# A change to a kernel

A Trainium2 kernel in Tile for eight cores. Each change is traced through the code before it is run; then its result is given, and at the end why.

## The inputs

From the reference program:

~~~python
kernel_name = 'mk_macaron_d1_jaxref_r8_a8f6b9'
_drawn_inputs = setup_float32
def setup_float32(seed: int=0):
    np.random.seed(seed)
    _w = jnp.asarray
    def _L0_attn_setup():
        import jax, jax.numpy as jnp
        import numpy as np
        B, L = (2, 512)
        D_MODEL, D_INNER, D_STATE, D_CONV, DT_RANK = (128, 256, 16, 4, 64)
        EPS = 1e-05
        key = jax.random.key(0)
        ks = jax.random.split(key, 8)
        s = lambda k, shape, scale=0.02: jax.random.normal(k, shape, jnp.float32) * scale
        A_init = jnp.tile(jnp.arange(1, D_STATE + 1, dtype=jnp.float32), (D_INNER, 1))
        return {'x': jax.random.normal(ks[0], (B, L, D_MODEL), jnp.float32), 'W_in': s(ks[1], (D_MODEL, 2 * D_INNER)), 'conv_w': s(ks[2], (D_INNER, D_CONV), 0.2), 'conv_b': jnp.zeros((D_INNER,), jnp.float32), 'W_x': s(ks[3], (D_INNER, DT_RANK + 2 * D_STATE)), 'W_dt': s(ks[4], (DT_RANK, D_INNER), 0.1), 'b_dt': jnp.full((D_INNER,), -4.6, jnp.float32), 'A_log': jnp.log(A_init), 'D_skip': jnp.ones((D_INNER,), jnp.float32), 'W_out': s(ks[5], (D_INNER, D_MODEL)), 'ln_g': jnp.ones((D_MODEL,), jnp.float32), 'ln_b': jnp.zeros((D_MODEL,), jnp.float32)}
    _L0_attn_in = _L0_attn_setup()
    def _L0_ffn_setup():
        import jax, jax.numpy as jnp
        import numpy as np
        B, S, DIM, FFN, E = (4, 256, 128, 512, 8)
        key = jax.random.key(0)
        k0, k1, k2, k3 = jax.random.split(key, 4)
        scale = 0.02
        return {'hidden_states': jax.random.normal(k0, (B, S, DIM), jnp.float32), 'router_w': jax.random.normal(k1, (DIM, E), jnp.float32) * scale, 'router_b': jnp.zeros((E,), jnp.float32), 'w1': jax.random.normal(k2, (E, DIM, 2 * FFN), jnp.float32) * scale, 'w2': jax.random.normal(k3, (E, FFN, DIM), jnp.float32) * scale}
    _L0_ffn_in = _L0_ffn_setup()
    _d = {'L0_attn_x': _L0_attn_in['x'], 'L0_attn_W_in': _L0_attn_in['W_in'], 'L0_attn_conv_w': _L0_attn_in['conv_w'], 'L0_attn_conv_b': _L0_attn_in['conv_b'], 'L0_attn_W_x': _L0_attn_in['W_x'], 'L0_attn_W_dt': _L0_attn_in['W_dt'], 'L0_attn_b_dt': _L0_attn_in['b_dt'], 'L0_attn_A_log': _L0_attn_in['A_log'], 'L0_attn_D_skip': _L0_attn_in['D_skip'], 'L0_attn_W_out': _L0_attn_in['W_out'], 'L0_attn_ln_g': _L0_attn_in['ln_g'], 'L0_attn_ln_b': _L0_attn_in['ln_b'], 'L0_ffn_router_w': _L0_ffn_in['router_w'], 'L0_ffn_router_b': _L0_ffn_in['router_b'], 'L0_ffn_w1': _L0_ffn_in['w1'], 'L0_ffn_w2': _L0_ffn_in['w2']}
    _x0 = _d['L0_attn_x']
    _d['L0_attn_x'] = jax.random.normal(jax.random.fold_in(jax.random.key(0), 1), (2, 1024, 128), dtype=_x0.dtype)
    del _x0
    return _d
def setup_float32(seed=0):
    import zlib
    import numpy as np
    out = dict(_drawn_inputs(seed))
    spreads = {'L0_attn_conv_b': (0.0, 0.1),
     'L0_attn_b_dt': (-4.599999904632568, 0.6),
     'L0_attn_D_skip': (1.0, 0.2),
     'L0_attn_ln_g': (1.0, 0.2),
     'L0_attn_ln_b': (0.0, 0.1),
     'L0_ffn_router_b': (0.0, 0.8)}
    factors = {'L0_attn_W_x': 8.0,
     'L0_attn_W_dt': 8.0,
     'L0_attn_A_log': 8.0,
     'L0_ffn_router_w': 8.0,
     'L0_ffn_w1': 8.0,
     'L0_ffn_w2': 8.0}
    for name, (base, spread) in spreads.items():
        noise = np.random.default_rng([zlib.crc32(name.encode()), seed]).standard_normal(out[name].shape)
        drawn = base * np.exp(spread * noise) if base else spread * noise
        out[name] = jnp.asarray(drawn.astype(out[name].dtype))
    for name, factor in factors.items():
        out[name] = (out[name] * factor).astype(out[name].dtype)
    return out
def setup_inputs():
    return {k: jnp.asarray(v).astype(jnp.bfloat16) for k, v in setup_float32(0).items()}
~~~

## The kernel

This version passes the check below.

~~~python
import concourse.bass as bass
from concourse import mybir
from concourse.libnrt import (
    PhysicalAddress,
    get_dma_mask_from_physical,
    logical_to_physical_core_id,
)
from concourse.kernels.custom_comms.operand import DstId, remote_transfer
F32 = mybir.dt.float32
F16 = mybir.dt.float16
BF = mybir.dt.bfloat16
U32 = mybir.dt.uint32
I32 = mybir.dt.int32
ACTF = mybir.ActivationFunctionType
ALU = mybir.AluOpType
POOL = mybir.EngineType.Pool
PEE = mybir.EngineType.PE
P = 128
T = 256
NE = 8
S = 16
SH = 8
BL = 64
NOV = 3
NB = NE + NOV
SLOTS = NB * BL
NG = NE // 2 + NOV
ENG = 16
MINE = 1024
RM = 12582912.0
ACTE = mybir.EngineType.Activation
DVEE = mybir.EngineType.DVE
def input_shard_spec():
    return {
        "L0_attn_x": ("core_a", ("core_b", "hbm"), None),
        "L0_attn_A_log": (("core_b", "hbm"), None),
        "L0_attn_W_dt": (None, ("core_b", "hbm")),
        "L0_attn_b_dt": (("core_b", "hbm"),),
    }
def phys_of(arm, rank):
    base = arm.logical - arm.logical % 8
    return logical_to_physical_core_id(base + rank, arm.node_id_4, trn_type="TRN2")
def engines(ps, pds, per):
    taken, out = 0, []
    for pd in pds:
        free = get_dma_mask_from_physical(ps, pd) & ~taken
        mine = [e for e in range(ENG) if free >> e & 1][:per]
        assert len(mine) == per
        m = sum(1 << e for e in mine)
        taken |= m
        out.append(m)
    return out
def send(tcc, arm, moves, sem, per):
    ps = arm.pa.phys
    pds = [phys_of(arm, r) for r, _, _ in moves]
    masks = engines(ps, pds, per)
    tr = []
    for (r, src, dst), pd, m in zip(moves, pds, masks):
        pa = PhysicalAddress.from_phys(pd)
        tr.append(
            remote_transfer(
                dst_ids=[DstId(rid=pa.rid, pnc=pa.pnc)],
                dma_engine_mask=m,
                remote_sem=sem.sem,
                src=src,
                dst=dst,
            )
        )
    tcc.remote_dma_fused(tr)
def kernel(tc, ins, outs):
    nc = tc.nc
    with (
        tc.tile_pool(name="sb", bufs=1) as sb,
        tc.tile_pool(name="rot", bufs=3) as rot,
        tc.tile_pool(name="dr", bufs=1, space=bass.MemoryType.DRAM) as dr,
        tc.manual_schedule(engines={ACTE, POOL, PEE, DVEE}),
    ):
        build(tc, nc, ins, outs, sb, rot, dr)
def build(tc, nc, ins, outs, sb, rot, dr):
    V, A, G, PE, SP = nc.vector, nc.scalar, nc.gpsimd, nc.tensor, nc.sync
    full = lambda t: t[tuple(slice(None) for _ in t.shape)]
    g = lambda k: full(ins["L0_attn_" + k])
    r = lambda k: full(ins["L0_ffn_" + k])
    out = full(outs[0])
    def st(name, shape, dt=F16):
        return sb.tile(shape, dt, name=name)
    def psum(name):
        return tc.tile_pool(name=name, bufs=1, space=bass.MemoryType.PSUM)
    def mm(o, l, x, a=True, z=True):
        PE.matmul(o, lhsT=l, rhs=x, start=a, stop=z)
    LNEXP = "natural_log_exp_and_others"
    x_sb = st("x_sb", [P, 2, P], BF)
    SP.dma_start(out=x_sb[:], in_=g("x")[0].rearrange("(p j) d -> p j d", j=2))
    rw = st("rw", [P, NE], BF)
    A.dma_start(out=rw[:], in_=r("router_w"))
    rb = st("rb", [P, NE], BF)
    SP.dma_start(out=rb[:], in_=r("router_b").partition_broadcast(P))
    A.preload_act_table_set(LNEXP)
    w1 = st("w1", [P, NE, 1024], BF)
    w2 = st("w2", [P, NE, 4, P], BF)
    for e in range(0, NE, 2):
        SP.dma_start(out=w1[:, e:e + 2, :], in_=r("w1")[e:e + 2].rearrange("e p f -> p e f"))
    for e in range(0, NE, 2):
        SP.dma_start(out=w2[:, e:e + 2], in_=r("w2")[e:e + 2].rearrange("e (p k) d -> p e k d", k=4))
    w_in = st("w_in", [P, 512], BF)
    SP.dma_start(out=w_in[:], in_=g("W_in"))
    cw = st("cw", [P, 256, 4], BF)
    SP.dma_start(out=cw[:], in_=g("conv_w").partition_broadcast(P))
    w_x = st("w_x", [P, 2, 96], BF)
    SP.dma_start(out=w_x[:], in_=g("W_x").rearrange("(h p) c -> p h c", p=P))
    w_dt = st("w_dt", [64, 2, 64], BF)
    SP.dma_start(out=w_dt[:], in_=g("W_dt").unsqueeze(1).to_broadcast([64, 2, 64]))
    a_log = st("a_log", [P, SH], BF)
    for hf in range(2):
        SP.dma_start(out=a_log[hf * 64:(hf + 1) * 64, :], in_=g("A_log")[:, hf * SH:(hf + 1) * SH])
    w_out = st("w_out", [P, 2, P], BF)
    SP.dma_start(out=w_out[:], in_=g("W_out").rearrange("(h p) c -> p h c", p=P))
    vecs = st("vecs", [2, 3, P], BF)
    for i, k in enumerate(("conv_b", "D_skip")):
        SP.dma_start(out=vecs[:, i, :], in_=g(k).rearrange("(h p) -> h p", p=P))
    for hf in range(2):
        SP.dma_start(out=vecs[0:1, 2, hf * 64:(hf + 1) * 64], in_=g("b_dt").unsqueeze(0))
    ln_g = st("ln_g", [P, P], BF)
    SP.dma_start(out=ln_g[:], in_=g("ln_g").partition_broadcast(P))
    ln_b = st("ln_b", [P, P], BF)
    SP.dma_start(out=ln_b[:], in_=g("ln_b").partition_broadcast(P))
    imprecise = dict(allow_small_or_imprecise_dtypes=True)
    ones16 = st("ones16", [P, P])
    V.memset(ones16[:], 1.0)
    fill = st("fill", [P, 256])
    V.memset(fill[:], 0.0)
    eps = st("eps", [P, 1], F32)
    V.memset(eps[:], 1e-5)
    nrm8 = st("nrm8", [P, NE], F32)
    V.memset(nrm8[:], -RM)
    id16 = st("id16", [P, P])
    G.affine_select(out=id16[:], in_=ones16[:], pattern=[[-1, P]], compare_op=ALU.is_equal,
                    fill=0.0, base=0, channel_multiplier=1)
    dconst = st("dconst", [P, NE], F32)
    G.iota(dconst[:], pattern=[[-BL, NE]], base=NE * BL - BL, channel_multiplier=0, **imprecise)
    V.tensor_scalar(dconst[:], dconst[:], BL * RM, None, ALU.add)
    U16 = st("U16", [P, P])
    G.affine_select(out=U16[:], in_=ones16[:], pattern=[[1, P]], compare_op=ALU.is_gt,
                    fill=0.0, base=0, channel_multiplier=-1)
    G.affine_select(out=U16[:], in_=U16[:], pattern=[[1, P]], compare_op=ALU.not_equal,
                    fill=float(-MINE), base=0, channel_multiplier=-1)
    iota8 = st("iota8", [P, NE], U32)
    G.iota(iota8[:], pattern=[[1, NE]], base=0, channel_multiplier=0)
    e64 = st("e64", [P, 2, NE])
    G.iota(e64[:, 0, :], pattern=[[BL, NE]], base=MINE, channel_multiplier=0, **imprecise)
    G.memset(e64[:, 1, :], -BL / 2)
    G.affine_select(out=e64[:], in_=e64[:], pattern=[[0, 2], [0, NE]], compare_op=ALU.is_equal,
                    fill=0.0, base=0, channel_multiplier=1)
    iotaB = st("iotaB", [P, BL])
    G.iota(iotaB[:], pattern=[[1, BL]], base=-MINE, channel_multiplier=0, **imprecise)
    iotaO = st("iotaO", [P, NOV * BL])
    G.iota(iotaO[:], pattern=[[1, NOV * BL]], base=NE * BL, channel_multiplier=0, **imprecise)
    iota3 = st("iota3", [1, NOV], F32)
    G.iota(iota3[:], pattern=[[1, NOV]], base=0, channel_multiplier=0, **imprecise)
    slotp = st("slotp", [P, NG], F32)
    G.iota(slotp[:, 0:4], pattern=[[P, 4]], base=0, channel_multiplier=1, **imprecise)
    G.iota(slotp[:, 4:NG], pattern=[[BL, NOV]], base=NE * BL, channel_multiplier=1, **imprecise)
    ysb = st("ysb", [P, NG, P])
    V.memset(ysb[:, 4:NG, :], 0.0)
    rcs = st("rcs", [P, 1, NE], F32)
    halo = st("halo", [2, 2, 2, P])
    xcA = st("xcA", [64, 4, T])
    drA = st("drA", [64, 4, T])
    BA = st("BA", [P, 4, 2, S])
    CA = dr.tile([S, 4, T], F16, name="CA")
    Y = st("Y", [P, 2, T])
    fin = st("fin", [P, 8, 2, P], BF)
    V.memset(halo[:], 0.0)
    G.memset(fin[:], 0.0)
    def warm(n, tile_):
        for _ in range(n):
            mm(tile_[:, 0:256], ones16[:], fill[:])
    def rstd(mv, tag, sd=False):
        rs = rot.tile([P, 2, 2], F32, name="rs" + tag)
        A.activation(rs[:, 0, :], mv[:, :, 1], ACTF.Ln, bias=eps[:])
        if sd:
            A.activation(rs[:, 1, :], rs[:, 0, :], ACTF.Exp, scale=0.5)
        A.activation(rs[:, 0, :], rs[:, 0, :], ACTF.Exp, scale=-0.5)
        return rs[:, 0, :], rs[:, 1, :]
    def stats(src, tag, mid=(None, None)):
        sb_ = rot.tile([P, 2, 6], F32, name="st" + tag)
        mv = rot.tile([P, 2, 2], F32, name="mv" + tag)
        for j in range(2):
            V.bn_stats(sb_[:, j, :], src(j))
            if mid[j]:
                mid[j]()
        for j in range(2):
            V.bn_aggr(mv[:, j, :], sb_[:, j, :])
        return mv
    def ffn(*args, **kw):
        with psum("psf") as ps:
            ffn_body(ps, *args, **kw)
    def ffn_body(ps, parts, src, res, dst, tag, xdt, mid=(None, None)):
        def bank():
            return ps.tile([P, 512], F32, name="q" + tag, bufs=6)
        def acc():
            return ps.tile([P, 512], F32, name="acc" + tag, bufs=2)
        first = tag == "1"
        np_ = len(parts)
        xT = rot.tile([P, np_, T], xdt, name="xT" + tag, bufs=1)
        pts = [bank() for _ in parts]
        warm(9 if first else 8, pts[0])
        if first:
            pr = acc()
            mm(pr[:, 0:NE], ones16[:], rw[:])
        mv = stats(src, "f", mid)
        for part, pt in zip(parts, pts):
            for j in range(2):
                mm(pt[:, j * P:(j + 1) * P], part[:, j, :], id16[:])
        for i in range(np_ - 1):
            A.copy(xT[:, i, :], pts[i][:, 0:T])
        rs, sd = rstd(mv, "f", True)
        if first:
            V.tensor_copy(rcs[:, 0, :], pr[:, 0:NE])
        kk = rot.tile([P, 2, NE], F32, name="kk")
        kb = rot.tile([P, 2, NE], F32, name="kb")
        V.tensor_tensor(out=kk[:], in0=rcs[:].to_broadcast([P, 2, NE]), in1=mv[:, :, 0:1].to_broadcast([P, 2, NE]), op=ALU.mult)
        V.tensor_copy(xT[:, np_ - 1, :], pts[-1][:, 0:T])
        V.tensor_tensor(out=kb[:], in0=rb[:].unsqueeze(1).to_broadcast([P, 2, NE]), in1=sd.unsqueeze(2).to_broadcast([P, 2, NE]), op=ALU.mult)
        V.tensor_tensor(out=kk[:], in0=kb[:], in1=kk[:], op=ALU.subtract)
        xn = rot.tile([P, 2, P], F16, name="xn")
        for j in range(2):
            G.tensor_scalar(xn[:, j, :], src(j), mv[:, j, 0:1], rs[:, j:j + 1], ALU.subtract, ALU.mult)
        pl = acc()
        warm(5 if first else 3, pl)
        for j in range(2):
            for i in range(np_):
                mm(pl[:, j * NE:(j + 1) * NE], xT[:, i, j * P:(j + 1) * P], rw[:], i == 0, i == np_ - 1)
        lg = rot.tile([P, 2, NE], F32, name="lg")
        V.tensor_tensor(out=lg[:], in0=pl[:, 0:2 * NE].rearrange("p (j e) -> p j e", j=2), in1=kk[:], op=ALU.add)
        mx = rot.tile([P, 2, 8], F32, name="mx")
        mi = rot.tile([P, 2, 8], U32, name="mi")
        oh = rot.tile([P, 2, NE], F16, name="oh")
        for j in range(2):
            V.max(mx[:, j, :], lg[:, j, :])
        for j in range(2):
            V.max_index(mi[:, j, :], mx[:, j, :], lg[:, j, :])
        nmx = rot.tile([P, 2], F32, name="nmx")
        V.scalar_tensor_tensor(out=nmx[:], in0=mx[:, :, 0], scalar=-1.0, in1=rs, op0=ALU.mult, op1=ALU.mult)
        ex = rot.tile([P, 2, NE], F32, name="ex")
        sm = rot.tile([P, 2], F32, name="sm")
        mp = rot.tile([P, 2], F32, name="mp")
        def weight(j):
            A.activation(ex[:, j, :], lg[:, j, :], ACTF.Exp, bias=nmx[:, j:j + 1], scale=rs[:, j:j + 1], accum_out=sm[:, j:j + 1])
        weight(0)
        V.tensor_tensor(out=oh[:], in0=iota8[:].unsqueeze(1).to_broadcast([P, 2, NE]),
                        in1=mi[:, :, 0:1].to_broadcast([P, 2, NE]), op=ALU.is_equal)
        pr_ = bank()
        pk = acc()
        cs = pr_[:, 0:2 * NE].rearrange("p (j e) -> p j e", j=2)
        cq = pk[:, 2 * NE:4 * NE].rearrange("p (j e) -> p j e", j=2)
        cnt = pk[:, 4 * NE:5 * NE]
        warm(5, pk)
        mm(cs[:, 0, :], U16[:], oh[:, 0, :])
        mm(cs[:, 1, :], ones16[:], oh[:, 0, :], True, False)
        mm(cs[:, 1, :], U16[:], oh[:, 1, :], False, True)
        csS = rot.tile([P, 2, 4], F32, name="csS")
        A.copy(csS[:], cs[:, :, 4:8])
        weight(1)
        A.preload_act_table_set("silu_and_others")
        mm(cnt, ones16[:], e64[:, 1, :], True, False)
        mm(cnt, ones16[:], oh[:, 0, :], False, False)
        mm(cnt, ones16[:], oh[:, 1, :], False, True)
        for j in range(2):
            mm(cq[:, j, :], ones16[:], e64[:, 0, :], True, False)
            if j:
                mm(cq[:, j, :], ones16[:], oh[:, 0, :], False, False)
            mm(cq[:, j, :], U16[:], oh[:, j, :], False, True)
        OH = rot.tile([P, 2, SLOTS], F16, name="OH", bufs=1)
        def pick(j, e0=0, e1=4):
            V.tensor_tensor(out=OH[:, j, e0 * BL:e1 * BL].rearrange("p (e r) -> p e r", r=BL),
                            in0=cs[:, j, e0:e1].unsqueeze(2).to_broadcast([P, e1 - e0, BL]),
                            in1=iotaB[:].unsqueeze(1).to_broadcast([P, e1 - e0, BL]), op=ALU.is_equal)
        for e in range(4, NE - 1):
            for j in range(2):
                G.tensor_scalar(OH[:, j, e * BL:(e + 1) * BL], iotaB[:], csS[:, j, e - 4:e - 3], None, ALU.is_equal)
        def gather(t, lo, hi):
            for j in range(2):
                mm(t[:, 0:hi - lo], xn[:, j, :], OH[:, j, lo:hi], j == 0, j == 1)
        ov = rot.tile([P, NE], F32, name="ov")
        inc = rot.tile([P, NE], F32, name="inc")
        dd = rot.tile([P, NE], F32, name="dd")
        gq = rot.tile([P, 2, NE], F32, name="gq")
        pos = rot.tile([P, 2], F32, name="pos")
        p16 = rot.tile([P, 2], F16, name="p16")
        eq = rot.tile([1, NOV, NE], F32, name="eq")
        ef = rot.tile([1, NOV], F32, name="ef")
        ei = rot.tile([1, NOV], I32, name="ei")
        xs = rot.tile([P, SLOTS], F16, name="xs", bufs=1)
        ga, gb, go = bank(), bank(), bank()
        warm(4, ga)
        pick(0)
        V.tensor_scalar(ov[:], cnt, (1.0 - 1e-3) / BL, RM, ALU.mult, ALU.add)
        pick(1)
        gather(ga, 0, 256)
        warm(2, go)
        V.tensor_tensor_scan(out=inc[:], data0=nrm8[:], data1=ov[:], initial=0.0, op0=ALU.add, op1=ALU.add)
        V.scalar_tensor_tensor(out=dd[:], in0=ov[:], scalar=float(-BL), in1=dconst[:], op0=ALU.mult, op1=ALU.add)
        V.tensor_tensor(out=eq[:], in0=inc[0:1, :].unsqueeze(1).to_broadcast([1, NOV, NE]),
                        in1=iota3[:].unsqueeze(2).to_broadcast([1, NOV, NE]), op=ALU.is_le)
        V.scalar_tensor_tensor(out=dd[:], in0=inc[:], scalar=float(BL), in1=dd[:], op0=ALU.mult, op1=ALU.add)
        V.tensor_copy(xs[:, 0:256], ga[:, 0:256])
        V.scalar_tensor_tensor(out=gq[:], in0=cs, scalar=float(BL - MINE), in1=dd[:].unsqueeze(1).to_broadcast([P, 2, NE]),
                               op0=ALU.is_ge, op1=ALU.mult)
        V.reduce_sum(ef[:], eq[:], axis=mybir.AxisListType.X)
        V.tensor_tensor(out=gq[:], in0=cq, in1=gq[:], op=ALU.add)
        V.tensor_scalar(ei[:], ef[:], float(NE - 1), None, ALU.min)
        V.tensor_tensor(out=gq[:], in0=gq[:], in1=oh[:], op=ALU.mult)
        pick(0, 7, 8)
        V.reduce_sum(pos[:], gq[:], axis=mybir.AxisListType.X)
        pick(1, 7, 8)
        for j in range(2):
            V.tensor_scalar(OH[:, j, 512:], iotaO[:], pos[:, j:j + 1], None, ALU.is_equal)
        OT = rot.tile([P, NG, T], F16, name="OT", bufs=1)
        posb = rot.tile([P, T], F16, name="posb")
        def back():
            ppb = acc()
            for j in range(2):
                mm(ppb[:, j * P:(j + 1) * P], p16[:, j:j + 1].to_broadcast([P, P]), id16[:])
            A.copy(posb[:], ppb[:, 0:T])
            for q in (0, 1, 2, 4, 5):
                G.tensor_scalar(OT[:, q, :], posb[:], slotp[:, q:q + 1], None, ALU.is_equal)
        ev = []
        def w1_of(b, half, k):
            if b < NE:
                w = w1[:, b, half * 512:(half + 1) * 512]
            else:
                w = w1[:, bass.ds(ev[b - NE], 1), half * 512:(half + 1) * 512].rearrange("p a f -> p (a f)")
            return w.rearrange("p (m k) -> p k m", k=4)[:, k, :]
        def w2_of(b, k):
            if b < NE:
                return w2[:, b, k, :]
            return w2[:, bass.ds(ev[b - NE], 1), k, :].rearrange("p a d -> p (a d)")
        hh = rot.tile([P, NB, 4, BL], F16, name="hh", bufs=1)
        def up(step):
            qs = [bank(), bank()]
            n = len(step) * 256
            for half in range(2):
                for i, b in enumerate(step):
                    for k in range(4):
                        c = (4 * i + k) * BL
                        yield lambda c=c, b=b, half=half, k=k: mm(
                            qs[half][:, c:c + BL], w1_of(b, half, k), xs[:, b * BL:(b + 1) * BL])
            def evac():
                sa = rot.tile([P, 512], F16, name="sa")
                A.activation(sa[:, 0:n], qs[0][:, 0:n], ACTF.Silu)
                b0 = step[0]
                V.tensor_tensor(out=hh[:, b0:b0 + len(step)].rearrange("p b k t -> p (b k t)"), in0=qs[1][:, 0:n],
                                in1=sa[:, 0:n], op=ALU.mult)
            yield evac
        def run(gen):
            for f in gen:
                f()
        def mix(main, side, every):
            n = 0
            for f in main:
                f()
                n += 1
                if n % every == 0:
                    f2 = next(side, None)
                    if f2 is not None:
                        f2()
        def chain(*steps):
            for s_ in steps:
                yield from up(s_)
        side = chain((8, 9), (10,))
        run(up((0, 1)))
        A.copy(p16[:], pos[:])
        *s23, e23 = up((2, 3))
        run((f for f in s23))
        gather(gb, 256, 512)
        A.copy(xs[:, 256:512], gb[:, 0:256])
        gather(go, 512, SLOTS)
        V.tensor_copy(xs[:, 512:], go[:, 0:NOV * BL])
        e23()
        back()
        _, vals = nc.values_load_multi_w_load_instructions(
            ei[:], engines=[PEE], min_val=0, max_val=NE - 1,
            skip_runtime_bounds_check_because="clamped to 0..7 above")
        ev.extend(vals)
        mix(up((4, 5)), side, 2)
        mix(up((6, 7)), side, 2)
        run(side)
        for q in (6, 3):
            V.tensor_scalar(OT[:, q, :], posb[:], slotp[:, q:q + 1], None, ALU.is_equal)
        ya, yb, yc, yd_, ye = acc(), bank(), bank(), acc(), bank()
        def down(blocks):
            for b in blocks:
                if b < 4:
                    o = ya[BL * (b % 2):BL * (b % 2) + BL, b // 2 * P:b // 2 * P + P]
                elif b < NE:
                    o = (yb if b < 6 else yc)[BL * (b % 2):BL * (b % 2) + BL, 0:P]
                elif b < NE + 2:
                    o = yd_[0:BL, (b - NE) * P:(b - NE + 1) * P]
                else:
                    o = ye[0:BL, 0:P]
                for k in range(4):
                    yield lambda b=b, k=k, o=o: mm(o, hh[:, b, k, :], w2_of(b, k), k == 0, k == 3)
        run(down((0, 1, 2, 3)))
        A.copy(ysb[:, 0:2, :].rearrange("p a b -> p (a b)"), ya[:, 0:256])
        side = down((8, 9, 10))
        mix(down((4, 5, 6, 7)), side, 1)
        run(side)
        A.copy(ysb[:, 2, :], yb[:, 0:P])
        V.reciprocal(mp[:], sm[:])
        V.tensor_scalar(mp[:], mp[:], 0.5, None, ALU.mult)
        V.tensor_copy(ysb[0:BL, 4:6, :].rearrange("p a b -> p (a b)"), yd_[0:BL, 0:2 * P])
        A.copy(ysb[0:BL, 6, :], ye[0:BL, 0:P])
        A.preload_act_table_set(LNEXP)
        V.tensor_copy(ysb[:, 3, :], yc[:, 0:P])
        py = [bank(), bank()]
        order = (0, 1, 2, 4, 5, 6, 3)
        for j in range(2):
            for q in order:
                mm(py[j][:, 0:P], OT[:, q, j * P:(j + 1) * P], ysb[:, q, :], q == order[0], q == order[-1])
        for j in range(2):
            V.scalar_tensor_tensor(out=dst(j), in0=py[j][:, 0:P], scalar=mp[:, j:j + 1], in1=res(j),
                                   op0=ALU.mult, op1=ALU.add)
    def mixer(ps):
        def bb():
            return ps.tile([P, 1024], F32, name="bb", bufs=3)
        def acc():
            return ps.tile([P, 512], F32, name="acc", bufs=2)
        pv = acc()
        for i in range(2):
            mm(pv[:, 2 * i:2 * i + 2], vecs[:, i, :], id16[0:2, 0:2])
        mm(pv[:, 4:5], vecs[0:1, 2, :], id16[0:1, 0:1])
        cols = st("cols", [P, 5], F32)
        Wk = st("Wk", [P, 4, 256])
        for k in (3, 2, 1, 0):
            G.tensor_tensor(out=Wk[:, k, :], in0=w_in[:, 0:256], in1=cw[:, :, k], op=ALU.mult)
        I2 = st("I2", [P, 64])
        G.tensor_tensor(out=I2[:], in0=id16[:, 0:64], in1=id16[:, 64:128], op=ALU.add)
        Aneg = st("Aneg", [P, SH], F32)
        xn2 = st("xn2", [P, 2, P])
        mvb = stats(lambda j: x1[:, j, :], "b")
        V.tensor_copy(cols[:], pv[:, 0:5])
        rsb, _ = rstd(mvb, "b")
        A.activation(Aneg[:], a_log[:], ACTF.Exp)
        A.preload_act_table_set("silu_and_others")
        for j in (1, 0):
            V.tensor_scalar(xn2[:, j, :], x1[:, j, :], mvb[:, j, 0:1], rsb[:, j:j + 1], ALU.subtract, ALU.mult)
        for arm in tc.SwitchCoreId([POOL], n=256):
            rank = arm.logical % 8
            slot = 0 if (rank % 4) != 3 else 1
            send(tcc, arm, [((rank & 4) + ((rank + 1) & 3), xn2[P - 2:P, :, :], halo[:, slot, :, :])], s_halo, 8)
        G.tensor_scalar(Aneg[:], Aneg[:], -1.0, None, ALU.mult)
        tcc.wait_inc(s_halo, 8, acquire=[halo[:]])
        x1b = st("x1b", [P, 2, P], F32)
        for j in range(2):
            G.tensor_tensor(out=x1b[:, j, :], in0=x1[:, j, :], in1=ln_b[:], op=ALU.add)
        pt = bb()
        warm(8, pt)
        for j in (1, 0):
            mm(pt[:, j:T:2], xn2[:, j, :], id16[:])
        xT = st("xT", [P, T])
        V.tensor_copy(xT[:], pt[:, 0:T])
        pc = bb()
        warm(2, pc)
        hT = st("hT", [P, 4])
        ph = acc()
        def conv(h):
            for k in (3, 2, 1, 0):
                sft = 3 - k
                mm(pc[:, h * 512 + sft:h * 512 + T], Wk[:, k, h * P:(h + 1) * P], xT[:, 0:T - sft], k == 3, False)
        def edge(h):
            for k in range(3):
                mm(pc[:, h * 512:h * 512 + 3 - k], Wk[:, k, h * P:(h + 1) * P], hT[:, k + 1:4], False, k == 2)
        conv(0)
        for j in range(2):
            mm(ph[:, j:4:2], halo[:, 0, j, :], id16[0:2, 0:2])
        V.tensor_copy(hT[:], ph[:, 0:4])
        conv(1)
        edge(0)
        edge(1)
        pz = bb()
        for h in range(2):
            mm(pz[:, h * T:(h + 1) * T], w_in[:, 256 + h * P:256 + (h + 1) * P], xT[:])
        xc = st("xc", [P, 2, T])
        sz = st("sz", [P, 2, T])
        for h in range(2):
            A.activation(xc[:, h, :], pc[:, h * 512:h * 512 + T], ACTF.Silu, bias=cols[:, h:h + 1])
        for arm in tc.SwitchCoreId([POOL], n=256):
            rank = arm.logical % 8
            q, die = rank % 4, rank & 4
            send(tcc, arm, [(die + p, xc[(p % 2) * 64:(p % 2) * 64 + 64, p // 2, :], xcA[:, q, :]) for p in range(4)], s_xc, 4)
        A.activation(sz[:].rearrange("p a b -> p (a b)"), pz[:, 0:512], ACTF.Silu)
        A.preload_act_table_set("softplus")
        pd = acc()
        warm(3, pd)
        for h in range(2):
            mm(pd[0:96, 0:T], w_x[:, h, :], xc[:, h, :], h == 0, h == 1)
        dbl = st("dbl", [96, T])
        V.tensor_copy(dbl[:], pd[0:96, 0:T])
        pB = acc()
        for j in range(2):
            for h in range(2):
                mm(pB[:, j * S:(j + 1) * S], xc[:, h, j * P:(j + 1) * P], w_x[:, h, 64:80], h == 0, h == 1)
        BT = st("BT", [P, 2, S])
        V.tensor_copy(BT[:].rearrange("p a b -> p (a b)"), pB[:, 0:2 * S])
        for arm in tc.SwitchCoreId([POOL], n=256):
            rank = arm.logical % 8
            q, die = rank % 4, rank & 4
            send(tcc, arm, [(die + p, dbl[0:64, :], drA[:, q, :]) for p in range(4)], s_dr, 4)
            send(tcc, arm, [(die + p, BT[:].rearrange("p j c -> p (j c)"), BA[:, q].rearrange("p j c -> p (j c)"))
                            for p in range(4)], s_b, 4)
            send(tcc, arm, [(die + p, dbl[80:96, :], CA[:, q, :]) for p in range(4)], s_c, 4)
        tcc.wait_inc(s_dr, 16, acquire=[drA[:]])
        tcc.wait_inc(s_b, 16, acquire=[BA[:]])
        tcc.wait_inc(s_xc, 16, acquire=[xcA[:]])
        yd = st("yd", [P, 2, T])
        for h in range(2):
            V.scalar_tensor_tensor(out=yd[:, h, :], in0=xc[:, h, :], scalar=cols[:, 2 + h:3 + h], in1=sz[:, h, :],
                                   op0=ALU.mult, op1=ALU.mult)
        B8 = BA[:].rearrange("p q j c -> p (q j) c")
        NBD = 6
        Bds = [st(f"Bd{sl}", [P, 8, 2, P]) for sl in range(NBD)]
        BUs = {sl: st(f"BU{sl}", [P, 8, 2, 64]) for sl in range(NBD, SH)}
        B32 = st("B32", [P, 8, 2, SH - NBD], F32)
        def make_bd(sl, c):
            G.affine_select(out=Bds[sl][:, 4 * c:4 * c + 4],
                            in_=B8[:, 4 * c:4 * c + 4, sl:sl + SH + 1:SH].unsqueeze(3).to_broadcast([P, 4, 2, P]),
                            pattern=[[0, 4], [0, 2], [-1, P]], compare_op=ALU.is_equal, fill=0.0, base=0,
                            channel_multiplier=1)
        make_bd(0, 0)
        tcc.wait_inc(s_c, 16, acquire=[CA[:]])
        make_bd(0, 1)
        G.tensor_copy(B32[:], B8.rearrange("p i (hf s) -> p i hf s", hf=2)[:, :, :, NBD:])
        for sl in range(1, NBD):
            make_bd(sl, 0)
            make_bd(sl, 1)
        xcf = xcA[:].rearrange("p q t -> p (q t)")
        drf = drA[:].rearrange("p q t -> p (q t)")
        dtf = st("dt", [P, 4 * T], F32)
        u = st("u", [64, 4 * T])
        U8 = st("U8", [P, 8, 64])
        pdt = [acc(), acc()]
        warm(10, pdt[0])
        half = [slice(0, 512), slice(512, 1024)]
        for c in range(2):
            mm(pdt[c][:], w_dt[:].rearrange("p a b -> p (a b)"), drf[:, half[c]])
        pu = bb()
        for c in range(2):
            A.activation(dtf[:, half[c]], pdt[c][:], ACTF.Softplus, bias=cols[:, 4:5])
        warm(8, pu)
        A.preload_act_table_set(LNEXP)
        for c in range(2):
            V.tensor_tensor(out=u[:, half[c]], in0=dtf[0:64, half[c]], in1=xcf[:, half[c]], op=ALU.mult)
        pbs, dAs, hss, hCs = {}, {}, {}, {}
        todo = [(sl, i, hf) for sl in range(NBD, SH) for i in range(8) for hf in range(2)]
        def scale_u(n):
            for sl, i, hf in todo[:n]:
                A.activation(BUs[sl][:, i, hf, :], U8[:, i, :], ACTF.Copy, scale=B32[:, i, hf, sl - NBD:sl - NBD + 1])
            del todo[:n]
        def feed(sl):
            pbs[sl] = bb()
            if sl >= NBD:
                warm(7, pbs[sl])
                for i in range(8):
                    mm(pbs[sl][:, i * P:(i + 1) * P], BUs[sl][:, i].rearrange("p a b -> p (a b)"), id16[:])
                return
            for i in range(8):
                for hf in range(2):
                    mm(pbs[sl][hf * 64:(hf + 1) * 64, i * P:(i + 1) * P], U8[:, i, :], Bds[sl][:, i, hf, :])
        def decay(sl, a=0, z=1024):
            if sl not in dAs:
                dAs[sl] = rot.tile([P, 4 * T], F16, name="dA")
            A.activation(dAs[sl][:, a:z], dtf[:, a:z], ACTF.Exp, scale=Aneg[:, sl:sl + 1])
        pb0 = [acc(), acc()]
        for c in range(2):
            for i in range(4 * c, 4 * c + 4):
                mm(pu[:, c * 512 + (i % 4) * 64:c * 512 + (i % 4 + 1) * 64], u[:, i * P:(i + 1) * P], id16[0:64, 0:64])
            decay(0, 512 * c, 512 * c + 512)
            V.tensor_copy(U8[:, 4 * c:4 * c + 4].rearrange("p a b -> p (a b)"), pu[:, c * 512:c * 512 + 256])
            if c == 0:
                warm(2, pb0[0])
            for i in range(4 * c, 4 * c + 4):
                for hf in range(2):
                    mm(pb0[c][hf * 64:(hf + 1) * 64, (i % 4) * P:(i % 4 + 1) * P], U8[:, i, :], Bds[0][:, i, hf, :])
        Cb = st("Cb", [P, SH, 4 * T])
        for sl in range(SH):
            for hf in range(2):
                SP.dma_start(out=Cb[hf * 64:(hf + 1) * 64, sl, :],
                             in_=CA[sl + SH * hf, :, :].rearrange("q t -> (q t)").partition_broadcast(64))
        ys = st("ys", [64, 4, T])
        on_pool = (1, 2, 3, 4, 5)
        LAST = SH - 1
        def scan(sl, a, z):
            if a == 0:
                hss[sl] = rot.tile([P, 4 * T], F16, name="hs", bufs=7)
                hCs[sl] = rot.tile([P, 4 * T], F16, name="hC", bufs=7)
            V.tensor_tensor_scan(out=hss[sl][:, a:z], data0=dAs[sl][:, a:z], data1=pbs[sl][:, a:z] if sl else pb0[a // 512][:],
                                 initial=0.0 if a == 0 else hss[sl][:, a - 1:a], op0=ALU.mult, op1=ALU.add)
        def times_c(sl, a, z):
            (G if sl in on_pool else V).tensor_tensor(out=hCs[sl][:, a:z], in0=hss[sl][:, a:z], in1=Cb[:, sl, a:z], op=ALU.mult)
        def ysum(sl):
            cuts = [(0, 512), (512, 1024)] if sl < LAST else [(0, 512), (512, 768), (768, 1024)]
            for a, z in cuts:
                c = a // 512
                mm(yacc[c][0:64, a - 512 * c:z - 512 * c], I2[:], hCs[sl][:, a:z], sl == 0, sl == LAST and z % 512 == 0)
        for sl in range(1, 3):
            feed(sl)
            decay(sl)
        yacc = [acc(), acc()]
        scan(0, 0, 512)
        scan(0, 512, 1024)
        scale_u(2)
        feed(3)
        decay(3)
        scale_u(5)
        scan(1, 0, 1024)
        times_c(0, 0, 1024)
        ysum(0)
        feed(4)
        decay(4)
        scale_u(5)
        scan(2, 0, 1024)
        times_c(1, 0, 1024)
        feed(5)
        decay(5)
        scale_u(5)
        scan(3, 0, 1024)
        times_c(2, 0, 1024)
        ysum(1)
        feed(6)
        decay(6)
        scale_u(15)
        scan(4, 0, 1024)
        times_c(3, 0, 1024)
        ysum(2)
        feed(7)
        decay(7)
        scan(5, 0, 1024)
        times_c(4, 0, 1024)
        ysum(3)
        scan(6, 0, 1024)
        times_c(5, 0, 1024)
        ysum(4)
        spare = bb()
        warm(7, spare)
        ysum(5)
        scan(7, 0, 768)
        times_c(6, 0, 1024)
        ysum(6)
        times_c(7, 0, 768)
        scan(7, 768, 1024)
        times_c(7, 768, 1024)
        ysum(7)
        A.copy(ys[:, 0:2, :].rearrange("p a b -> p (a b)"), yacc[0][0:64, :])
        V.tensor_copy(ys[:, 2:4, :].rearrange("p a b -> p (a b)"), yacc[1][0:64, :])
        for arm in tc.SwitchCoreId([POOL], n=256):
            rank = arm.logical % 8
            q, die = rank % 4, rank & 4
            send(tcc, arm, [(die + p, ys[:, p, :], Y[(q % 2) * 64:(q % 2) * 64 + 64, q // 2, :]) for p in range(4)], s_y, 4)
        tcc.wait_inc(s_y, 16, acquire=[Y[:]])
        yg = st("yg", [P, 2, T])
        po = bb()
        warm(7, po)
        for j in range(2):
            for h in range(2):
                mm(po[:, j * 512:j * 512 + P], yd[:, h, j:T:2], w_out[:, h, :], h == 0, False)
        for h in range(2):
            V.tensor_tensor(out=yg[:, h, :], in0=Y[:, h, :], in1=sz[:, h, :], op=ALU.mult)
        for h in range(2):
            for j in range(2):
                mm(po[:, j * 512:j * 512 + P], yg[:, h, j:T:2], w_out[:, h, :], False, h == 1)
        mvc = stats(lambda j: po[:, j * 512:j * 512 + P], "c")
        rsc, _ = rstd(mvc, "c")
        an = st("an", [P, 2, P], F32)
        for j in range(2):
            V.scalar_tensor_tensor(out=an[:, j, :], in0=po[:, j * 512:j * 512 + P], scalar=mvc[:, j, 0:1], in1=ln_g[:],
                                   op0=ALU.subtract, op1=ALU.mult)
        for j in range(2):
            V.scalar_tensor_tensor(out=x2[:, j, :], in0=an[:, j, :], scalar=rsc[:, j:j + 1], in1=x1b[:, j, :],
                                   op0=ALU.mult, op1=ALU.add)
            A.copy(xhi[:, j, :], x2[:, j, :])
    def split(j):
        V.tensor_tensor(out=xlo[:, j, :], in0=x2[:, j, :], in1=xhi[:, j, :], op=ALU.subtract)
    x1 = st("x1", [P, 2, P], F32)
    x2 = st("x2", [P, 2, P], F32)
    xhi = st("xhi", [P, 2, P], BF)
    xlo = st("xlo", [P, 2, P])
    with tc.collective(replica_groups=[list(range(8))], sems=8,
                       shared_outs=[halo[:], xcA[:], drA[:], BA[:], CA[:], Y[:], fin[:]]) as tcc:
        s_halo, s_xc, s_dr, s_b, s_c, s_y, s_near, s_far = tcc.sems
        ffn([x_sb], lambda j: x_sb[:, j, :], lambda j: x_sb[:, j, :], lambda j: x1[:, j, :], "1", BF)
        with psum("psm") as ps:
            mixer(ps)
        x3 = st("x3", [P, 2, P], BF)
        ffn([xhi, xlo], lambda j: x2[:, j, :], lambda j: x2[:, j, :], lambda j: x3[:, j, :], "2", F16,
            mid=(lambda: split(0), lambda: split(1)))
        for arm in tc.SwitchCoreId([POOL], n=256):
            rank = arm.logical % 8
            if rank:
                for j in range(2):
                    send(tcc, arm, [(0, x3[:, j, :], fin[:, rank, j, :])], s_near if rank < 4 else s_far, 8)
            else:
                tcc.wait_inc(s_near, 3 * 16, acquire=[fin[:, 1:4]])
                tcc.wait_inc(s_far, 4 * 16, acquire=[fin[:, 4:8]])
        of = out.rearrange("b (c p j) d -> p (b c) (j d)", c=4, p=P)
        SP.dma_start(out=of[:, 0], in_=x3[:].rearrange("p j d -> p (j d)"))
        A.dma_start(out=of[:, 1:4], in_=fin[:, 1:4].rearrange("p q j d -> p q (j d)"))
        SP.dma_start(out=of[:, 4:8], in_=fin[:, 4:8].rearrange("p q j d -> p q (j d)"))
~~~

## The check

Each version is built for the chip and then run in the instruction-level simulator with its race detector on. The run must end, and the outputs must be finite and agree with the reference within bounds. A version can fail by a data race, a semaphore race, a deadlock, NaN or inf, wrong values, a read of memory that it has not written, or a refusal by the build. The simulator fills memory that was never written with NaN and refuses most reads of bytes that still belong to an earlier tile. Tile gives a tile its slot at its first write; tiles of one tag take their slots in the order in which the code first writes them, while other ready work may be reordered; a deadlock over slots is found when the kernel is built.

## Change 1, to the kernel above

~~~diff
--- before.py
+++ after.py
@@ -171,7 +171,6 @@
     Y = st("Y", [P, 2, T])
     fin = st("fin", [P, 8, 2, P], BF)
     V.memset(halo[:], 0.0)
-    G.memset(fin[:], 0.0)
     def warm(n, tile_):
         for _ in range(n):
             mm(tile_[:, 0:256], ones16[:], fill[:])
@@ -544,10 +543,10 @@
         half = [slice(0, 512), slice(512, 1024)]
         for c in range(2):
             mm(pdt[c][:], w_dt[:].rearrange("p a b -> p (a b)"), drf[:, half[c]])
-        pu = bb()
+        pu = [bb(), bb()]
         for c in range(2):
             A.activation(dtf[:, half[c]], pdt[c][:], ACTF.Softplus, bias=cols[:, 4:5])
-        warm(8, pu)
+        warm(8, pu[0])
         A.preload_act_table_set(LNEXP)
         for c in range(2):
             V.tensor_tensor(out=u[:, half[c]], in0=dtf[0:64, half[c]], in1=xcf[:, half[c]], op=ALU.mult)
@@ -573,10 +572,11 @@
             A.activation(dAs[sl][:, a:z], dtf[:, a:z], ACTF.Exp, scale=Aneg[:, sl:sl + 1])
         pb0 = [acc(), acc()]
         for c in range(2):
-            for i in range(4 * c, 4 * c + 4):
-                mm(pu[:, c * 512 + (i % 4) * 64:c * 512 + (i % 4 + 1) * 64], u[:, i * P:(i + 1) * P], id16[0:64, 0:64])
+            for i in range(4):
+                mm(pu[c][:, i * 64:(i + 1) * 64], u[:, (4 * c + i) * P:(4 * c + i + 1) * P], id16[0:64, 0:64])
+        for c in range(2):
             decay(0, 512 * c, 512 * c + 512)
-            V.tensor_copy(U8[:, 4 * c:4 * c + 4].rearrange("p a b -> p (a b)"), pu[:, c * 512:c * 512 + 256])
+            V.tensor_copy(U8[:, 4 * c:4 * c + 4].rearrange("p a b -> p (a b)"), pu[c][:, 0:256])
             if c == 0:
                 warm(2, pb0[0])
             for i in range(4 * c, 4 * c + 4):
~~~

### Trace

1. The diff, hunk by hunk.
 - Hunk 1 deletes `G.memset(fin[:], 0.0)`. It touches the SBUF tile `fin` [P, 8, 2, P] BF. No semaphore or shape changes.
 - Hunk 2 turns `pu` from one `bb()` tile into two, and `warm(8, pu)` now writes `pu[0]`. It touches PSUM tag "bb", bufs=3.
 - Hunk 3 runs all eight transposes of `u` first, into `pu[c][:, i * 64:(i + 1) * 64]`. A second loop then does decay, copy to `U8` and the `pb0` matmuls.

2. PSUM space. A `bb` tile is 1024 fp32 = 4096 bytes, two banks. Three slots make 6 banks, and `acc` with two slots of one bank makes 8. The Trainium skill gives 8 banks per partition. The slot count is unchanged, so space closes.

3. Does the extra `bb()` deadlock the rotation? First writes run pt, pc, pz, pu[0], pu[1], pbs[1], pbs[2], pbs[3].
 - pu[0] needs pt free, whose last reader is `V.tensor_copy(xT[:], pt[:, 0:T])`.
 - pu[1] needs pc free, whose readers are the two Silu activations into `xc`. They precede the exchanges feeding `u`.
 - pbs[1] needs pz free, whose reader is the Silu into `sz`, earlier on the scalar queue than Softplus.
 - pbs[2] needs pu[0] free after the c=0 copy into `U8`, and pbs[3] needs pu[1] free after the c=1 copy. Both copies are issued on the vector queue before `scan(0, 0, 512)`.
 Every release precedes what waits on it, so no cycle appears. Later tiles, through `spare` and `po`, wait on scans or on the `yg`-independent warm-up only. This closes.

4. Transpose indices.
 - c=0, i=0: `u[:, 0:128]` into pu[0] columns 0:64.
 - c=0, i=3: `u[:, 384:512]` into 192:256.
 - c=1, i=0: `u[:, 512:640]` into pu[1] 0:64.
 - c=1, i=3: `u[:, 896:1024]` into 192:256.
 Contraction is over 64 partitions, `id16[0:64, 0:64]` is [64, 64], and the output is [128, 64]. The copy of `pu[c][:, 0:256]` fills `U8[:, 4 * c:4 * c + 4]`, also 256 values. All are written before being read.

5. Do the start flags harm anything? Each transpose has start and stop, and overwrites. The skill says `first_mm` clears bits, not data, so earlier columns of the bank survive. `warm(8, pu[0])` writes 0:256, and the four transposes overwrite all of it. pu[1] gets no warm-up and needs none. PE and vector engine now use separate tiles, so no bank is shared.

6. Cross-engine order around `pb0`. The vector queue runs u half 0, u half 1, copy 0, copy 1. PE runs eight transposes, warm-up of `pb0[0]`, pb0 c=0, then pb0 c=1. Copy 0 needs only the first four transposes. `pb0[0]` takes the slot of `pdt[0]`, whose reader is Softplus c=0, earlier on the scalar queue. Nothing waits backwards, so hunks 2 and 3 are sound.

7. Who writes `fin` once the memset is gone? The only remaining writer is `send(tcc, arm, [(0, x3[:, j, :], fin[:, rank, j, :])], ...)`, whose destination is always rank 0. On core 0, ranks 1..7 with j=0,1 fill `fin[:, 1:8]`. The waits are 3 * 16 for near and 4 * 16 for far: two sends of 8 per rank give 16. The final DMAs do not read slot 0. Core 0 is therefore fully written.

8. On cores 1 to 7, is `fin` read? The closing lines stand outside the `SwitchCoreId` arms: `A.dma_start(out=of[:, 1:4], in_=fin[:, 1:4]...)` and `SP.dma_start(out=of[:, 4:8], in_=fin[:, 4:8]...)`. Every core executes them. On rank 3, for instance, no transfer names it as destination and the `else` arm with the waits is not taken. Its 7 slots × 256 bf16 per partition hold whatever the memory had. `shared_outs` names the buffer; no printed line shows it filling one.

9. Could another receive buffer close this by comparison? `xcA`, `drA`, `BA`, `CA` and `Y` get data on every core from four peers, and `halo` keeps `V.memset`, because one slot is not sent. `fin` is the one buffer left partly received without a fill. The doubt that only core 0's rows matter does not remove the read itself, which the check names as a failure.

10. Forecast. The PSUM split is harmless. The deleted memset leaves seven cores copying never-written `fin` to `out`, on every schedule. The expected first failure is that read of unwritten memory, showing as NaN fill in the source of the final DMAs. What remains open is whether the simulator objects to a plain DMA on cores other than 0.

Verdict before the run: it reads memory that it has not written, or goes out of bounds (chance of passing: 14 in 100).

### Result

The version read memory that it had not written, or went out of bounds.

~~~text
concourse.bass_interp.WorkerFailure: Worker process crashed during simulation: 2 (exit code 1), 3 (exit code 1), 4 (exit code 1), 5 (exit code 1), 6 (exit code 1), 7 (exit code 1), 8 (exit code 1)
Worker 2 raised RuntimeError: Attempt to read data for sbuf tensor fin_185 (id: 40) accessed memory that's uninitialized
(The other workers' errors are in this exception's `raised`, and on stderr.)
~~~

## Trying a fix

Steps 7, 8 and 10 found this fault. The message names `fin_185`, an SBUF tensor read uninitialized, and workers 2 to 8 crash: seven workers, matching step 8's cores 1 to 7 if workers count from one. Core 0, fully received, is absent. The repair must fill `fin` on every core before the sends.

~~~diff
--- before.py
+++ after.py
@@ -172,4 +172,5 @@
     fin = st("fin", [P, 8, 2, P], BF)
     V.memset(halo[:], 0.0)
+    G.memset(fin[:], 0.0)
     def warm(n, tile_):
         for _ in range(n):
~~~

Every core again fills all of `fin` before the collective opens, so the closing DMAs of cores 1 to 7 read zeros, while core 0 receives slots 1 to 7 over them. The memset stands where the passing kernel had it, so it adds no new order or space. The remaining risk is the PSUM split that the crash might have hidden: the third `bb` slot passes to `pu[1]`, and by steps 3 and 6 its releases come in time. Chance of passing: 90 in 100.

The patched version passed the check.

The run confirms that filling `fin` cures the fault; the patched version was not run on a chip. It gives up the first hunk and keeps the `pu` split. "must fill `fin` on every core" is too strong: core 0 reads only slots 1 to 7, all received, and nobody reads slot 0. `fin[:, 1:8]` on cores 1 to 7 would do. "the third `bb` slot passes to `pu[1]`" is false: `pu[1]` takes the slot of `pc`, the second.

## Why change 1 failed

The check's own rule decides: memory must be written before it is read. Before the change the fill protected the closing DMAs, which stand after the `SwitchCoreId` arms, on every core that receives nothing in `fin`.

On a chip the seven cores would copy stale bytes into their `out`. In the passing code those rows are zeros there, and rank 0 receives all it reads, so likely only the checker objects (not run).

The trace in hindsight. Step 8 decided it, with step 7: rank 0 alone receives, yet every core reads.

Two side statements are false, in steps 5 and 9, and one in step 3 is wrong in a detail. Step 3 allows a wait on a warm-up: in rotation order `spare` takes the slot of `pbs[5]` and `po` that of `pbs[6]`, so they wait on scan 5 and scan 6 respectively, and neither on a warm-up. Step 5: "PE and vector engine now use separate tiles, so no bank is shared": PE writes and the vector engine reads the same `pu[c]`, one after the other, and the old `pu` already kept its two halves in different banks. Step 9: `xcA` and the others get data "from four peers": `die + p` for p in 0 to 3 includes the core itself, so three peers and itself.

None touches the verdict. The result settles step 10's open doubt: the simulator does object to a plain DMA on the other cores. The patched version keeps hunks 2 and 3 and passes, which agrees with step 6 that they are sound.

To carry over. When a change deletes the fill of a buffer that remote sends write, list for each core which slots it receives, and compare that with every read of the buffer that the core executes, those outside the per-core arms included.
